# A change to a kernel

A Trainium2 kernel in raw Bass. Each change is traced through the code before it is run; then its result is given, and at the end why.

## The inputs

From the reference program:

~~~python
kernel_name = 'mk_decoder_postln_d1_seqx_r4_9c9e71'
~~~

The reference program's inputs, by name, type and shape:

~~~text
x: float32 [4, 512, 1024]
ctx_4096: float32 [4, 1601, 1024]
L0_attn_w_down: float32 [128, 1024]
L0_attn_b_down: float32 [128]
L0_attn_w_up: float32 [1024, 128]
L0_attn_b_up: float32 [1024]
L0_attn_gate1: float32 []
L0_attn_hy_in_w: float32 [552, 128]
L0_attn_hy_conv_w: float32 [288, 1, 7]
L0_attn_hy_conv_b: float32 [288]
L0_attn_hy_dt_bias: float32 [4]
L0_attn_hy_A_log: float32 [4]
L0_attn_hy_D: float32 [4]
L0_attn_hy_fcD_w: float32 [4, 256]
L0_attn_hy_norm_w: float32 [256]
L0_attn_hy_out_w: float32 [128, 256]
L0_xattn_Wq_d: float32 [1024, 128]
L0_xattn_W_qk: float32 [128, 1024]
L0_xattn_Wkv_d: float32 [1024, 64]
L0_xattn_Wv_u: float32 [64, 1024]
L0_ffn_gate_w: int32 [1024, 3584]
L0_ffn_gate_z: int32 [8, 3584]
L0_ffn_gate_s: float32 [8, 3584]
L0_ffn_up_w: int32 [1024, 3584]
L0_ffn_up_z: int32 [8, 3584]
L0_ffn_up_s: float32 [8, 3584]
L0_ffn_down_w: int32 [3584, 1024]
L0_ffn_down_z: int32 [28, 1024]
L0_ffn_down_s: float32 [28, 1024]
~~~

## The kernel

This version passes the check below. Parts that the changes do not touch are left out, as marked.

~~~python
import concourse.bass as bass
from concourse import mybir
from contextlib import ExitStack
F32 = mybir.dt.float32
F32R = mybir.dt.float32r
I32 = mybir.dt.int32
ALU = mybir.AluOpType
ACT = mybir.ActivationFunctionType
AX = mybir.AxisListType.X
P = 128
L, NB = 4, 512
TOK = L * NB
HID = 1024
KC = HID // P
QT = NB // P
NT = TOK // P
DM, DIN, DST, NH, HD, TAPS = 128, 256, 16, 4, 64, 7
CONV = DIN + 2 * DST
ZD = DIN + 2 * NH
RING = 4
INTER = 3584
NKV = 1601
LAT = 64
KCHUNK = [402, 400, 400, 399]
KSTART = [0, 402, 802, 1202]
CW = 402
CSTART = [0, 402, 804, NKV - CW]
NCH = L * len(CSTART)
CXR = 3
WINDOWS = (range(0, 3), range(3, 7), range(7, 8))
PAIR_BANK = (3, 4, 5, 3, 4, 5, 2, 3)
NXC = L * QT * CONV
NSZ = L * QT * DIN
KEYS_AT = 5
CN_STEPS = (6, 7)
NKT = -(-NKV // P)
KPAD = NKT * P
CN_TURNS = [range(0, 8), range(8, NKT)]
HEADS = 16
def keys_of(shared):
    out, at = {}, 0
    for name, n in (("kv", KPAD), ("wqk", HEADS * LAT), ("wv", HEADS * LAT),
                    ("wqs", 4 * LAT), ("cn", L * NKT * LAT)):
        out[name] = shared[:, at:at + n]
        at += n
    out["wqk"] = out["wqk"].rearrange("p (h e) -> p h e", e=LAT)
    out["wqs"] = out["wqs"].rearrange("p (j a e) -> p j a e", j=2, a=2)
    out["cn"] = out["cn"].rearrange("p (b t e) -> p b t e", b=L, e=LAT)
    return out
def mixer(nc, d, ctxT, wkv_in, wqd_in, wqk_in, wv_in, kvd, cq, ident, shared, x1):
    with ExitStack() as ctx:
        def sb(name, shape, dt=F32):
            return ctx.enter_context(nc.sbuf_tensor(name, shape, dt))
        def sem(name):
            return ctx.enter_context(nc.semaphore("a_" + name))
        T, V, S, G, Q = nc.tensor, nc.vector, nc.scalar, nc.gpsimd, nc.sync
        first, small = sem("first"), sem("small")
        xin, xres, stored = [sem("xin0"), sem("xin1")], [sem(f"xres{k}") for k in range(RING)], [sem(f"out{k}") for k in range(RING)]
        s_down, s_gelu, s_xmid = sem("down"), sem("gelu"), sem("xmid")
        s_clamp, s_aexp, s_gexp, s_ones, s_half, s_prep = (sem(n) for n in ("clamp", "aexp", "gexp", "ones", "half", "prep"))
        s_z, s_sz, s_dt = sem("z"), sem("sz"), sem("dt")
        s_abs, s_exp, s_ln, s_e1, s_decay_in, s_decay = (sem(n) for n in ("abs", "exp", "ln", "e1", "decay_in", "decay"))
# ... lines 63 to 119 left out
        ps = [ctx.enter_context(nc.psum_tensor(f"a_ps{k}", [P, 512], F32)) for k in range(8)]
# ... lines 121 to 126 left out
        MIXES = (3, 0, 1, 2)
        CHUNKS = [(l, b) for b in MIXES for l in reversed(range(L))]
        OUTS = MIXES
# ... lines 130 to 144 left out
            def residual(t):
                Q.dma_start(xr[:, t % RING, :], d["x"][t * P:(t + 1) * P, :]).then_inc(xres[t % RING], 16)
# ... lines 147 to 181 left out
            def channels_first(i, k):
                l, b = CHUNKS[k]
                T.wait_ge(s_xc, i * NT + k + 1)
                if k >= 2:
                    T.wait_ge(s_xst, i * NT + k - 1)
                else:
                    T.wait_ge(s_dt, (i + 1) * NT)
                for c in range(2):
                    ins = T.transpose(ps[k % 2][:, c * P:(c + 1) * P], xc[:, l, b, c * P:(c + 1) * P], ident[:, :])
                ins.then_inc(s_tr, 1)
            def x_fcd(i, k):
                l, b = CHUNKS[k]
                t = l * QT + b
                T.wait_ge(s_xst, i * NT + k + 1)
                for c in range(2):
                    ins = T.matmul(ps[2][:, t * NH:(t + 1) * NH], xst[:, c, t * P:(t + 1) * P], fcd[:, c, :],
                                   start=(c == 0), stop=(c == 1))
                return ins
            def context(window):
                for pair in WINDOWS[window]:
                    for j in (2 * pair, 2 * pair + 1):
                        T.wait_ge(s_cin[j % CXR], 16 * (j // CXR + 1))
                        for c in range(KC):
                            for z in range(2):
                                ins = T.matmul(ps[PAIR_BANK[pair]][z * LAT:(z + 1) * LAT, j % 2 * CW // 2:(j % 2 + 1) * CW // 2],
                                               wkv[:, c, :], cx[:, j % CXR, c, z * CW // 2:(z + 1) * CW // 2], start=(c == 0), stop=(c == KC - 1))
                        ins.then_inc(s_cmm, 1)
# ... lines 209 to 260 left out
            def up(t):
                if t >= 2:
                    T.wait_ge(s_res, 2 * (t - 1))
                for n in range(2):
                    ins = T.matmul(ps[2 * (t % 2) + n][:, :], u[:, t * P:(t + 1) * P], wup[:, n * 512:(n + 1) * 512],
                                   start=True, stop=True)
                ins.then_inc(s_up, 1)
            def turn_back(t):
                T.wait_ge(s_out, t + 1)
                for h in range(2):
                    if t:
                        T.wait_ge(s_xT, 2 * (t - 1) + h + 1)
                    for c in range(4):
                        ins = T.transpose(ps[4 + h][:, c * P:(c + 1) * P], xo[:, t % RING, (4 * h + c) * P:(4 * h + c + 1) * P], ident[:, :])
                    ins.then_inc(s_back, 1)
# ... lines 276 to 288 left out
            def turn_keys(k):
                T.wait_ge(s_kin, 32)
                T.wait_ge(s_pad, 1)
                if k:
                    T.wait_ge(s_cn, k)
                for t in CN_TURNS[k]:
                    ins = T.transpose(ps[7][:, (t - CN_TURNS[k][0]) * LAT:(t - CN_TURNS[k][0] + 1) * LAT],
                                      keys["kv"][0:LAT, t * P:(t + 1) * P], ident[0:LAT, 0:LAT])
                ins.then_inc(s_cnp, 1)
# ... lines 298 to 316 left out
            def keep_context(pair):
                S.wait_ge(s_cmm, 2 * pair + 2)
                if pair >= 2:
                    S.wait_ge(s_kvout[pair % 2], 64 * (pair // 2))
                S.copy(kv[:, pair % 2, :, :], ps[PAIR_BANK[pair]][:, 0:CW].rearrange("p (j k) -> p j k", j=2)).then_inc(s_cev, 1)
                S.wait_ge(s_cev, pair + 1)
                for j in (2 * pair, 2 * pair + 1):
                    for z in range(2):
                        seen = 4 * CW - NKV if j % 4 == 3 and z == 0 else 0
                        k0 = CSTART[j % 4] + z * CW // 2
                        S.dma_start(kvd[j // 4, :, k0 + seen:k0 + CW // 2],
                                    kv[z * LAT:(z + 1) * LAT, pair % 2, j % 2, seen:CW // 2]).then_inc(s_kvout[pair % 2], 16)
# ... lines 329 to 340 left out
                def channels_first(k):
                    l, b = CHUNKS[k]
                    t = l * QT + b
                    S.wait_ge(s_tr, i * NT + k + 1)
                    S.copy(xst[:, :, t * P:(t + 1) * P],
                           ps[k % 2][:, 0:2 * P].rearrange("p (c k) -> p c k", c=2)).then_inc(s_xst, 1)
# ... lines 347 to 353 left out
                def rms_norm(n):
                    b = OUTS[n]
                    S.wait_ge(s_yz, i * QT + n + 1)
                    for l in range(L):
                        ins = S.activation(sz[:, l, b, :], y[:, l, b, :], ACT.Square, accum_out=ss[:, b * L + l:b * L + l + 1])
                    ins.then_inc(s_sq, 1)
                    S.wait_ge(s_mean, i * QT + n + 1)
                    S.activation(rs[:, b * L:(b + 1) * L], rs[:, b * L:(b + 1) * L], ACT.Sqrt).then_inc(s_root, 1)
                def project_out(n):
                    b = OUTS[n]
                    if n == 0:
                        S.wait_ge(s_fcd, i + 1)
                    for z in range(2):
                        S.wait_ge(s_turn, i * 2 * QT + 2 * n + z + 1)
                        S.copy(xst_v[:, :, 2 * z:2 * z + 2, b, :],
                               ps[z][:, :].rearrange("p (c l k) -> p c l k", c=2, l=2)).then_inc(s_turned, 1)
                    S.wait_ge(s_proj, i * QT + n + 1)
                    S.copy(by_group(u[:, :])[:, :, b, :], ps[6 + n % 2][:, :].rearrange("p (l k) -> p l k", l=L)).then_inc(s_u, 1)
# ... lines 372 to 386 left out
            def std(t):
                S.wait_ge(s_var, t + 1)
                S.activation(rstd[:, t % RING:t % RING + 1], rstd[:, t % RING:t % RING + 1], ACT.Sqrt).then_inc(s_std, 1)
            def normalise(t):
                r = t % RING
                if t >= RING:
                    S.wait_ge(stored[r], 16 * (t // RING))
                S.wait_ge(s_nmr, t + 1)
                S.activation(xo[:, r, :], xr[:, r, :], ACT.Identity, bias=nmr[:, r:r + 1], scale=rstd[:, r:r + 1]).then_inc(s_out, 1)
                S.wait_ge(s_out, t + 1)
                S.dma_start(x1[t * P:(t + 1) * P, :], xo[:, r, :]).then_inc(stored[r], 16)
            def keep_turned(t):
                if t >= 2:
                    S.wait_ge(s_lat, t - 1)
                for h in range(2):
                    S.wait_ge(s_back, 2 * t + h + 1)
                    S.copy(xT[:, t % 2, 4 * h:4 * h + 4, :], ps[4 + h][:, :].rearrange("p (c k) -> p c k", c=4)).then_inc(s_xT, 1)
            def keep_latent(b):
                S.wait_ge(s_lat, QT * (b + 1))
                S.copy(cq[:, b * NB:(b + 1) * NB], ps[6 + b % 2][:, :]).then_inc(s_cq, 1)
            def keep_keys(k):
                S.wait_ge(s_cnp, k + 1)
                chunk = CN_TURNS[k]
                S.copy(keys["cn"][:, 0, chunk[0]:chunk[-1] + 1, :],
                       ps[7][:, 0:len(chunk) * LAT].rearrange("p (t e) -> p t e", e=LAT)).then_inc(s_cn, 1)
# ... lines 412 to 423 left out
        def vector():
            n = 0
            def own(ins):
                nonlocal n
                n += 1
                ins.then_inc(s_own, 1)
# ... lines 430 to 450 left out
            for i in range(2):
# ... lines 452 to 489 left out
                for t in range(L):
                    for lo, hi, i_c, half in ((0, t, t - 1, 0), (t + 1, L, t + 1, 1)):
                        for s in range(lo, hi):
                            V.tensor_tensor(mm[:, :, t, s, :], gg[:, :, i_c, s].unsqueeze(2).broadcast_to([P, QT, NH]),
                                            dt[:, s, :, half * NH:(half + 1) * NH], ALU.mult)
                V.wait_ge(s_fcd, i + 1)
                for t in range(L):
# ... lines 497 to 501 left out
                V.wait_ge(s_decay, i + 1)
                for t, s, r, half in ((2, 0, 1, 0), (3, 1, 2, 0), (3, 0, 1, 0), (1, 3, 2, 1), (0, 2, 1, 1), (0, 3, 1, 1)):
                    ins = V.tensor_tensor(mm[:, :, t, s, :], mm[:, :, t, s, :], da[:, r, :, half * NH:(half + 1) * NH], ALU.mult)
                own(ins)
                V.wait_ge(s_own, n)
                for t, s, r, half in ((3, 0, 2, 0), (0, 3, 2, 1)):
                    ins = V.tensor_tensor(mm[:, :, t, s, :], mm[:, :, t, s, :], da[:, r, :, half * NH:(half + 1) * NH], ALU.mult)
                ins.then_inc(s_weights, 1)
                V.wait_ge(s_weights, i + 1)
# ... lines 511 to 521 left out
                    V.tensor_tensor(y[:, :, b, :], y[:, :, b, :], sz[:, :, b, :], ALU.mult).then_inc(s_yz, 1)
                def rms_norm(k):
                    b = OUTS[k]
                    r = slice(b * L, (b + 1) * L)
                    V.wait_ge(s_sq, i * QT + k + 1)
                    V.tensor_scalar(rs[:, r], ss[:, r], 1.0 / DIN, 1e-5, ALU.mult, ALU.add).then_inc(s_mean, 1)
                    V.wait_ge(s_root, i * QT + k + 1)
                    own(V.reciprocal(rs[:, r], rs[:, r]))
                    V.wait_ge(s_own, n)
                    V.tensor_tensor(y[:, :, b, :], y[:, :, b, :], rs[:, r].unsqueeze(2).broadcast_to([P, L, DIN]),
                                    ALU.mult).then_inc(s_normed, 1)
                mix(OUTS[0])
                for k in range(1, QT):
                    mix(OUTS[k])
                    rms_norm(k - 1)
                rms_norm(QT - 1)
            V.wait_ge(s_u, 2 * QT)
            own(V.tensor_scalar(xmid[:, :], xmid[:, :], gates[:, 0:1], None, ALU.mult))
            V.wait_ge(s_own, n)
            V.scalar_tensor_tensor(out=u[:, :], in0=u[:, :], scalar=gates[:, 1:2], in1=xmid[:, :],
                                   op0=ALU.mult, op1=ALU.add).then_inc(s_mix, 1)
            def project(t):
                nonlocal n
                r = t % RING
                V.wait_ge(s_bup, t + 1)
                V.wait_ge(s_up, t + 1)
                for k in range(2):
                    sl = slice(k * 512, (k + 1) * 512)
                    V.scalar_tensor_tensor(out=xr[:, r, sl], in0=xr[:, r, sl], scalar=2.0, in1=ps[2 * (t % 2) + k][:, :],
                                           op0=ALU.mult, op1=ALU.add).then_inc(s_res, 1)
                for k in range(2):
                    V.wait_ge(s_res, 2 * t + k + 1)
                    own(V.bn_stats(stats[:, r, k, :], xr[:, r, k * 512:(k + 1) * 512]))
                V.wait_ge(s_own, n)
                if t >= RING:
                    V.wait_ge(s_out, t - RING + 1)
                own(V.bn_aggr(mv[:, r, :], stats[:, r, :, :].rearrange("p a b -> p (a b)")))
                V.wait_ge(s_own, n)
                V.tensor_scalar(rstd[:, r:r + 1], mv[:, r, 1:2], 1e-5, None, ALU.add).then_inc(s_var, 1)
            def normalise(t):
                r = t % RING
                V.wait_ge(s_std, t + 1)
                own(V.reciprocal(rstd[:, r:r + 1], rstd[:, r:r + 1]))
                V.wait_ge(s_own, n)
                V.tensor_scalar(nmr[:, r:r + 1], mv[:, r, 0:1], rstd[:, r:r + 1], -1.0,
                                ALU.mult, ALU.mult).then_inc(s_nmr, 1)
            for t in range(NT):
                project(t)
                if t:
                    normalise(t - 1)
            normalise(NT - 1)
        def gpsimd():
            G.wait_ge(s_half, 1)
            def first_weights():
                G.wait_ge(s_mix, 1)
                G.memset(keys["kv"][:, NKV:KPAD], 0.0).then_inc(s_pad, 1)
                G.wait_ge(s_early, 32)
                G.tensor_copy(keys["wqs"][:, 0, :, :], keys["wqk"][:, 0:1, :].broadcast_to([P, 2, LAT]))
            for t in range(NT):
                if t == KEYS_AT:
                    first_weights()
                G.wait_ge(xres[t % RING], 16 * (t // RING + 1))
                G.tensor_tensor(xr[:, t % RING, :], xr[:, t % RING, :], bup[:, :], ALU.add).then_inc(s_bup, 1)
        sync()
        tensor()
        scalar()
        vector()
        gpsimd()
        nc.all_engine_barrier()
NHEAD = L * HEADS
UNITS = QT
PAIRS = 2 * NHEAD
SCOL = [110, 512, 1136, 1536]
SIDE = [(110, 912, 0, 802), (1136, 1935, 802, NKV)]
GROUPS = [4, 4, 4, 1]
TURNS = [(0, 0), (0, 1), (0, 2), (1, 0), (1, 1), (1, 2), (0, 3)]
BY_ACT = [(0, 2, 3, 6), (0, 3, 6)]
BY_DVE = [(1, 4, 5), (1, 2, 4, 5)]
CN_AT = {(3, 2): (1, 0), (4, 2): (1, 1), (6, 2): (2, 0), (7, 2): (2, 1), (10, 2): (3, 0), (11, 2): (3, 1)}
NBLK = INTER // P
BLOCKS = [(n, j) for j in range(NBLK) for n in "gud"]
PER_BATCH = len(BLOCKS) // L
LN_AT = 2
def heads_blocks(g):
    b, h = g // HEADS, g % HEADS
    return range(b * PER_BATCH + min(2 * h, PER_BATCH), b * PER_BATCH + min(2 * h + 2, PER_BATCH))
def ring_events():
    out = [("project", 0, 0)]
    for g in range(NHEAD + 1):
        for q in range(UNITS):
            if q == 0 and g:
                out += [("turn", 2 * g - 1, e) for e in (3, 4, 5, 6)]
            elif g < NHEAD and q:
                out += [("turn", 2 * g + (q - 1) // 2, e) for e in {1: (0, 1, 2), 2: (3, 4, 5, 6), 3: (0, 1, 2)}[q]]
            if q == 1 and g % 2 and g < NHEAD - 1:
                out.insert(-1, ("project", g + 1, 0))
            if q == 3 and g and g % 2 == 0:
                out.append(("output", g // 2 - 1, 0))
            if (g, q) in CN_AT:
                out.append(("cn", *CN_AT[g, q]))
    return out
def attention(nc, d, kvd, cq, ident, shared, raw, wint, x1, x2):
    with ExitStack() as ctx:
        def sb(name, shape, dt=F32):
            return ctx.enter_context(nc.sbuf_tensor(name, shape, dt))
        def sem(name):
            return ctx.enter_context(nc.semaphore("b_" + name))
        T, V, S, G, Q = nc.tensor, nc.vector, nc.scalar, nc.gpsimd, nc.sync
        kin = [sem(f"kin{b}") for b in range(L)]
        yin, stored = [sem("yin0"), sem("yin1")], [sem("stored0"), sem("stored1")]
        s_zero, s_kh0, s_kl0, s_kh, s_kl = (sem(n) for n in ("zero", "kh0", "kl0", "kh", "kl"))
        s_cnp, s_cn = sem("cn_ps"), sem("cn")
        s_q, s_qh, s_ql = sem("q"), sem("qh"), sem("ql")
        s_sa, s_sb, s_ma, s_mb, s_nm, s_ex = (sem(n) for n in ("sa", "sb", "max_a", "max_b", "nm", "ex"))
        s_tr, s_pa, s_pd, s_pv, s_ot = (sem(n) for n in ("tr", "p_act", "p_dve", "pv", "ot"))
        s_sm, s_rd, s_oc, s_op, s_yo, s_ya = (sem(n) for n in ("sm", "rd", "ot_copy", "out_ps", "yo", "ya"))
        s_own, s_var, s_std, s_nmr, s_norm = sem("vector_own"), sem("var"), sem("std"), sem("nmr"), sem("norm")
        s_rin, s_sub, s_cast = [sem("raw0"), sem("raw1")], sem("sub"), sem("cast")
        s_wout = [sem("wint0"), sem("wint1")]
        keys = keys_of(shared)
        wqk, wv, cn = (keys[n] for n in ("wqk", "wv", "cn"))
        y = [sb(f"b_y{j}", [P, QT, HID]) for j in range(2)]
        kvs = [keys["kv"], sb("b_kv1", [P, KPAD])]
        kh = [sb(f"b_kh{j}", [P, KPAD], F32R) for j in range(2)]
        kl = [sb(f"b_kl{j}", [P, KPAD], F32R) for j in range(2)]
        qs = [sb(f"b_qs{j}", [P, 2, NB], F32R) for j in range(2)]
        pr_all = sb("b_pr", [P, UNITS * KPAD])
        pt_all = sb("b_pt", [P, 2 * NKT * 2 * P])
        ot = sb("b_ot", [P, NB])
        yo = sb("b_yo", [P, 2, QT, 2 * LAT])
        rw = [sb(f"b_rw{j}", [P, HID], I32) for j in range(2)]
        rz = [sb(f"b_rz{j}", [P, HID], I32) for j in range(2)]
        mx = sb("b_mx", [P, 2])
        nm = sb("b_nm", [P, 2])
        den = sb("b_den", [P, 2, QT, 2])
        rd = sb("b_rd", [P, 2, QT])
        stats = sb("b_stats", [P, QT, 2, 6])
        mv = sb("b_mv", [P, QT, 2])
        rstd = sb("b_rstd", [P, QT])
        nmr = sb("b_nmr", [P, QT])
        sc = ctx.enter_context(nc.psum_tensor("b_sc", [P, 4 * 512], F32))
        tp = [ctx.enter_context(nc.psum_tensor(f"b_tp{k}", [P, 512], F32)) for k in range(3)]
        po = ctx.enter_context(nc.psum_tensor("b_po", [P, 512], F32))
        pr = [pr_all[:, q * KPAD:(q + 1) * KPAD] for q in range(UNITS)]
        pt = [pt_all[:, j * NKT * 2 * P:(j + 1) * NKT * 2 * P].rearrange("p (t e) -> p t e", t=NKT) for j in range(2)]
        x1_v = x1.rearrange("(b q p) f -> b p q f", b=L, p=P)
        x2_v = x2.rearrange("(b q p) f -> b p q f", b=L, p=P)
        EVENTS = ring_events()
        AT = {ev: n for n, ev in enumerate(EVENTS)}
        PER_HEAD = [len(BY_ACT[0]) + len(BY_ACT[1]), len(BY_DVE[0]) + len(BY_DVE[1])]
        def bank(ev):
            return tp[AT[ev] % 3]
        def copied(eng, pi, e):
            s = pi % 2
            if e in BY_ACT[s]:
                eng.wait_ge(s_pa, pi // 2 * PER_HEAD[0] + s * len(BY_ACT[0]) + BY_ACT[s].index(e) + 1)
            else:
                eng.wait_ge(s_pd, pi // 2 * PER_HEAD[1] + s * len(BY_DVE[0]) + BY_DVE[s].index(e) + 1)
        def bank_free(eng, ev):
            if AT[ev] >= 3:
                kind, g, e = EVENTS[AT[ev] - 3]
                if kind == "turn":
                    copied(eng, g, e)
                elif kind == "project":
                    eng.wait_ge(s_ql, g + 2)
                elif kind == "cn":
                    eng.wait_ge(s_cn, 2 * (g - 1) + e + 1)
                else:
                    eng.wait_ge(s_yo, g + 1)
        def sync():
            def load(i):
                if i < len(BLOCKS):
                    n, j = BLOCKS[i]
                    if i >= 2:
                        Q.wait_ge(s_wout[i % 2], 16 * (i // 2))
                    Q.dma_start(rw[i % 2][:, :], raw[n + "w"][j, :, :]).then_inc(s_rin[i % 2], 16)
                    Q.dma_start(rz[i % 2][:, :], raw[n + "z"][j:j + 1, :].broadcast_to([P, HID])).then_inc(s_rin[i % 2], 16)
            def block(i):
                n, j = BLOCKS[i]
                Q.wait_ge(s_cast, i + 1)
                Q.dma_start(wint[n][j, :, :], rw[i % 2][:, :].bitcast(F32)).then_inc(s_wout[i % 2], 16)
                load(i + 2)
            def batch_out(b):
                Q.wait_ge(s_norm, QT * (b + 1))
                Q.dma_start(x2_v[b, :, :, :], y[b % 2][:, :, :]).then_inc(stored[b % 2], 16)
                if b + 2 < L:
                    Q.wait_ge(stored[b % 2], 16)
                    load_residual(b + 2)
            def load_residual(b):
                Q.dma_start(y[b % 2][:, :, :], x1_v[b, :, :, :]).then_inc(yin[b % 2], 16)
            def load_keys(b):
                for z in range(2):
                    Q.dma_start(kvs[b % 2][z * LAT:(z + 1) * LAT, 0:NKV], kvd[b, :, :]).then_inc(kin[b], 16)
# ... lines 715 to 721 left out
            for b in range(L):
                for i in range(b * PER_BATCH, (b + 1) * PER_BATCH):
                    block(i)
                    if i == 8:
                        Q.wait_ge(s_kl, 1)
                        Q.wait_ge(s_cnp, 2)
                        load_keys(3)
                    if b and i == b * PER_BATCH + PER_BATCH - 4:
                        batch_out(b - 1)
            batch_out(L - 1)
            for k in range(2):
                Q.wait_ge(stored[k], 16 * L // 2)
                Q.wait_ge(s_wout[k], 16 * len(BLOCKS) // 2)
        def tensor():
            def turn_latent(b, k):
                ev = ("cn", b, k)
                T.wait_ge(kin[b], 32)
                bank_free(T, ev)
                chunk = CN_TURNS[k]
                for t in chunk:
                    ins = T.transpose(bank(ev)[:, (t - chunk[0]) * LAT:(t - chunk[0] + 1) * LAT],
                                      kvs[b % 2][0:LAT, t * P:(t + 1) * P], ident[0:LAT, 0:LAT])
                ins.then_inc(s_cnp, 1)
            def project(g):
                ev = ("project", g, 0)
                bank_free(T, ev)
                b, h = g // HEADS, g % HEADS
                T.matmul(bank(ev)[:, :], wqk[:, h:h + 2, :].rearrange("p a e -> p (a e)"), cq[:, b * NB:(b + 1) * NB],
                         start=True, stop=True).then_inc(s_q, 1)
            def scores(g, q):
                u, b = g * UNITS + q, g // HEADS
                for half in range(2):
                    if u:
                        T.wait_ge(s_ex, 2 * u - 1 + half)
                    else:
                        T.wait_ge(s_kl0, half + 1)
                    for n in (2 * half, 2 * half + 1):
                        w = KCHUNK[n] + KCHUNK[n] % 2
                        for z, k in enumerate((kh, kl)):
                            ins = T.matmul(sc[:, SCOL[n]:SCOL[n] + w], qs[g // 2 % 2][:, g % 2, q * P:(q + 1) * P],
                                           k[b % 2][:, KSTART[n]:KSTART[n] + w], start=(z == 0), stop=(z == 1))
                    ins.then_inc(s_sb if half else s_sa, 1)
            def turn(pi, e):
                ev = ("turn", pi, e)
                z, k = TURNS[e]
                bank_free(T, ev)
                u = 2 * pi + z
                T.wait_ge(s_ex, 2 * (2 * pi + 1) + 2 if k == 3 else 2 * u + 1 + (k > 0))
                n = 0
                for z in ((0, 1) if k == 3 else (z,)):
                    for c in range(4 * k, 4 * k + GROUPS[k]):
                        ins = T.transpose(bank(ev)[:, n * P:(n + 1) * P], pr[(2 * pi + z) % UNITS][:, c * P:(c + 1) * P], ident[:, :])
                        n += 1
                ins.then_inc(s_tr, 1)
            def weigh(pi, part):
                b, s = pi // 2 // HEADS, pi % 2
                if part == 0:
                    if pi >= 2:
                        T.wait_ge(s_ot, pi // 2)
                    copied(T, pi, 6)
                    copied(T, pi, 5)
                    if b and pi // 2 % HEADS == 0 and s == 0:
                        T.wait_ge(s_cn, 2 * b)
                for t in (range(0, 7), range(7, NKT))[part]:
                    z = t % 2
                    ins = T.matmul(po[z * LAT:(z + 1) * LAT, s * 256:(s + 1) * 256], cn[:, b, t, :], pt[s][:, t, :],
                                   start=(t < 2), stop=(t >= NKT - 2))
                if part == 1:
                    ins.then_inc(s_pv, 1)
            def output(j):
                ev = ("output", j, 0)
                T.wait_ge(s_ot, 2 * j + 2)
                bank_free(T, ev)
                n = j % (HEADS // 2)
                for q in range(QT):
                    ins = T.matmul(bank(ev)[:, q * P:(q + 1) * P], ot[:, q * P:(q + 1) * P],
                                   wv[:, n * P:(n + 1) * P], start=True, stop=True)
                ins.then_inc(s_op, 1)
            project(0)
            for g in range(NHEAD + 1):
                for q in range(UNITS):
                    if g < NHEAD:
                        if q == 0:
                            T.wait_ge(s_ql, g + 1)
                            if g == 0:
                                T.wait_ge(s_zero, 2)
                            elif g % HEADS == 0:
                                T.wait_ge(s_kl, g // HEADS)
                        scores(g, q)
                    if q == 0 and g:
                        for e in (3, 4, 5, 6):
                            turn(2 * g - 1, e)
                        weigh(2 * g - 2, 1)
                    if q == 1 and g < NHEAD:
                        turn(2 * g, 0)
                        turn(2 * g, 1)
                        if g % 2 and g < NHEAD - 1:
                            project(g + 1)
                        turn(2 * g, 2)
                    if q == 1:
                        if g:
                            weigh(2 * g - 1, 0)
                    if q == 2:
                        if g < NHEAD:
                            for e in (3, 4, 5, 6):
                                turn(2 * g, e)
                        if (g, q) in CN_AT:
                            turn_latent(*CN_AT[g, q])
                        if g:
                            weigh(2 * g - 1, 1)
                    if q == 3:
                        if g < NHEAD:
                            for e in (0, 1, 2):
                                turn(2 * g + 1, e)
                        if g and g % 2 == 0:
                            output(g // 2 - 1)
                        if g < NHEAD:
                            weigh(2 * g, 0)
        def scalar():
            for half, (lo, hi, k0, k1) in enumerate(SIDE):
                S.copy(kh[0][:, k0:k1], kvs[0][:, k0:k1]).then_inc(s_kh0, 1)
            def project(g):
                ps = bank(("project", g, 0))
                S.wait_ge(s_q, g // 2 + 1)
                S.copy(qs[g // 2 % 2][0:LAT, 0, :], ps[0:LAT, :]).then_inc(s_qh, 1)
                S.copy(qs[g // 2 % 2][LAT:P, 1, :], ps[LAT:P, :]).then_inc(s_qh, 1)
            def turn(pi, e):
                z, k = TURNS[e]
                if e not in BY_ACT[pi % 2]:
                    return
                ev = ("turn", pi, e)
                S.wait_ge(s_tr, 7 * pi + e + 1)
                if e == 0 and pi >= 2:
                    S.wait_ge(s_pv, pi - 1)
                if k == 3:
                    S.copy(pt[pi % 2][:, 12, :], bank(ev)[:, 0:2 * P]).then_inc(s_pa, 1)
                else:
                    S.copy(pt[pi % 2][:, 4 * k:4 * k + 4, z * P:(z + 1) * P],
                           bank(ev)[:, :].rearrange("p (t e) -> p t e", e=P)).then_inc(s_pa, 1)
            def out_latent(g):
                S.wait_ge(s_pv, 2 * g + 2)
                if g >= 2 and g % 2 == 0:
                    S.wait_ge(s_op, g // 2)
                S.copy(ot[g % 2 * LAT:(g % 2 + 1) * LAT, :], po[0:LAT, :]).then_inc(s_oc, 1)
            def std(b):
                S.wait_ge(s_var, b + 1)
                S.activation(rstd[:, :], rstd[:, :], ACT.Sqrt).then_inc(s_std, 1)
            project(0)
            for g in range(NHEAD + 1):
                for q in range(UNITS):
                    u = g * UNITS + q
                    late = {0: (2 * g - 1, 3, (6,)), 1: (2 * g, 0, (2,)), 2: (2 * g, 3, (6,)), 3: (2 * g + 1, 0, ())}[q]
                    pi, e, rest = late
                    if 0 <= pi < PAIRS and (g < NHEAD or q == 0):
                        turn(pi, e)
                    if g < NHEAD:
                        if q == 0 and g >= 2:
                            S.wait_ge(s_rd, g - 1)
                        if u >= UNITS:
                            S.wait_ge(s_tr, 7 * ((u - UNITS) // 2) + 7)
                        S.wait_ge(s_nm, u + 1)
                        for half, (lo, hi, k0, k1) in enumerate(SIDE):
                            S.activation(pr[q][:, k0:k1], sc[:, lo:hi], ACT.Exp, bias=nm[:, u % 2:u % 2 + 1],
                                         scale=0.125, accum_out=den[:, g % 2, q, half:half + 1]).then_inc(s_ex, 1)
                    if q == 1 and g % 2 and g < NHEAD - 1:
                        project(g + 1)
                    if 0 <= pi < PAIRS and (g < NHEAD or q == 0):
                        for e in rest:
                            turn(pi, e)
                    if q == 2 and g:
                        out_latent(g - 1)
                    if q == 3 and g % HEADS == LN_AT + 2 and g > HEADS:
                        std(g // HEADS - 1)
            std(L - 1)
            for k in range(QT):
                S.wait_ge(s_nmr, L)
                if k % 2:
                    S.activation(y[1][:, k, :], y[1][:, k, :], ACT.Identity, bias=nmr[:, k:k + 1], scale=rstd[:, k:k + 1]).then_inc(s_norm, 1)
        def vector():
            own = 0
            for t in (kh[0], kl[0], kh[1], kl[1]):
                ins = V.memset(t[:, NKV:KPAD].bitcast(F32), 0.0)
            ins.then_inc(s_zero, 1)
            def low_keys(half):
                at = (slice(None), slice(*SIDE[half][2:]))
                V.wait_ge(s_kh0, half + 1)
                V.tensor_tensor(kl[0][at], kvs[0][at], kh[0][at].bitcast(F32), ALU.subtract).then_inc(s_kl0, 1)
            def keep_latent(b, k):
                chunk = CN_TURNS[k]
                V.wait_ge(s_cnp, 2 * (b - 1) + k + 1)
                V.tensor_copy(cn[:, b, chunk[0]:chunk[-1] + 1, :],
                              bank(("cn", b, k))[:, 0:len(chunk) * LAT].rearrange("p (t e) -> p t e", e=LAT)).then_inc(s_cn, 1)
            def project(g):
                ps = bank(("project", g, 0))
                q = qs[g // 2 % 2]
                V.wait_ge(s_qh, g + 1)
                V.tensor_tensor(q[LAT:P, 0, :], ps[0:LAT, :], q[0:LAT, 0, :].bitcast(F32), ALU.subtract).then_inc(s_ql, 1)
                V.wait_ge(s_qh, g + 2)
                V.tensor_tensor(q[0:LAT, 1, :], ps[LAT:P, :], q[LAT:P, 1, :].bitcast(F32), ALU.subtract).then_inc(s_ql, 1)
            def turn(pi, e):
                z, k = TURNS[e]
                if e not in BY_DVE[pi % 2]:
                    return
                V.wait_ge(s_tr, 7 * pi + e + 1)
                if e == 1 and pi >= 2:
                    V.wait_ge(s_pv, pi - 1)
                V.tensor_copy(pt[pi % 2][:, 4 * k:4 * k + 4, z * P:(z + 1) * P],
                              bank(("turn", pi, e))[:, :].rearrange("p (t e) -> p t e", e=P)).then_inc(s_pd, 1)
            def sums(g):
                V.wait_ge(s_ex, (g + 1) * UNITS * 2)
                if g >= 2 and g % 2 == 0:
                    V.wait_ge(s_yo, g // 2)
                V.tensor_tensor(rd[:, g % 2, :], den[:, g % 2, :, 0], den[:, g % 2, :, 1], ALU.add).then_inc(s_sm, 1)
                V.wait_ge(s_sm, g + 1)
                V.reciprocal(rd[:, g % 2, :], rd[:, g % 2, :]).then_inc(s_rd, 1)
            def out_latent(g):
                V.wait_ge(s_oc, g + 1)
                h = slice(g % 2 * LAT, (g % 2 + 1) * LAT)
                V.tensor_tensor(ot[h, :], po[LAT:P, :], ot[h, :], ALU.add).then_inc(s_ot, 1)
            def output(j):
                V.wait_ge(s_op, j + 1)
                V.wait_ge(s_rd, 2 * j + 2)
                if j >= 2:
                    V.wait_ge(s_ya, j - 1)
                V.tensor_tensor(yo[:, j % 2, :, :].rearrange("p q (h e) -> p q h e", h=2),
                                bank(("output", j, 0))[:, :].rearrange("p (q h e) -> p q h e", q=QT, h=2),
                                rd[:, :, :].rearrange("p h q -> p q h").unsqueeze(3).broadcast_to([P, QT, 2, LAT]), ALU.mult).then_inc(s_yo, 1)
            def statistics(b, q, c):
                nonlocal own
                if q == 0 and c == 0:
                    V.wait_ge(s_ya, HEADS // 2 * (b + 1))
                V.bn_stats(stats[:, q, c, :], y[b % 2][:, q, c * 512:(c + 1) * 512]).then_inc(s_own, 1)
                own += 1
            def variance(b):
                nonlocal own
                V.wait_ge(s_own, own)
                for q in range(QT):
                    ins = V.bn_aggr(mv[:, q, :], stats[:, q, :, :].rearrange("p a b -> p (a b)"))
                ins.then_inc(s_own, 1)
                own += 1
                V.wait_ge(s_own, own)
                V.tensor_scalar(rstd[:, :], mv[:, :, 1], 1e-5, None, ALU.add).then_inc(s_var, 1)
            def factors(b):
                nonlocal own
                V.wait_ge(s_std, b + 1)
                V.reciprocal(rstd[:, :], rstd[:, :]).then_inc(s_own, 1)
                own += 1
                V.wait_ge(s_own, own)
                V.scalar_tensor_tensor(out=nmr[:, :], in0=mv[:, :, 0], scalar=-1.0, in1=rstd[:, :],
                                       op0=ALU.mult, op1=ALU.mult).then_inc(s_nmr, 1)
            def norm_piece(g, q):
                b, h = g // HEADS - 1, g % HEADS
                if b < 0:
                    return
                if LN_AT <= h < LN_AT + 2:
                    statistics(b, 2 * (h - LN_AT) + q // 2, q % 2)
                elif h == LN_AT + 2 and q == 1:
                    variance(b)
                elif h == LN_AT + 3 and q == 1:
                    factors(b)
            low_keys(0)
            project(0)
            low_keys(1)
            V.memset(kvs[1][:, NKV:KPAD], 0.0)
            for q in range(UNITS):
                ins = V.memset(pr[q][:, NKV:KPAD], 0.0)
            ins.then_inc(s_zero, 1)
            for g in range(NHEAD + 1):
                for q in range(UNITS):
                    u = g * UNITS + q
                    if g < NHEAD:
                        if u:
                            V.wait_ge(s_nm, u)
                        for half, (lo, hi, k0, k1) in enumerate(SIDE):
                            V.wait_ge(s_sb if half else s_sa, u + 1)
                            V.tensor_reduce(mx[:, half:half + 1], sc[:, lo:hi], AX, ALU.max).then_inc(s_mb if half else s_ma, 1)
                        if u >= 2:
                            V.wait_ge(s_ex, 2 * (u - 1))
                        V.wait_ge(s_mb, u + 1)
                        V.tensor_scalar(nm[:, u % 2:u % 2 + 1], mx[:, 0:1], mx[:, 1:2], -0.125, ALU.max, ALU.mult).then_inc(s_nm, 1)
                    pi, es = {0: (2 * g - 1, (4, 5)), 1: (2 * g, (1,)), 2: (2 * g, (4, 5)), 3: (2 * g + 1, (1, 2))}[q]
                    if 0 <= pi < PAIRS and (g < NHEAD or q == 0):
                        for e in es:
                            turn(pi, e)
                    if (g, q) in CN_AT:
                        keep_latent(*CN_AT[g, q])
                    if q == 0 and g:
                        sums(g - 1)
                    if q == 1 and g % 2 and g < NHEAD - 1:
                        project(g + 1)
                    if q == 2 and g:
                        out_latent(g - 1)
                    if q == 3 and g and g % 2 == 0:
                        output(g // 2 - 1)
                    if g < NHEAD:
                        norm_piece(g, q)
            for q in range(QT):
                for c in range(2):
                    statistics(L - 1, q, c)
            variance(L - 1)
            factors(L - 1)
            V.wait_ge(s_nmr, L)
            for k in (0, 2):
                V.tensor_scalar(y[1][:, k, :], y[1][:, k, :], rstd[:, k:k + 1], nmr[:, k:k + 1], ALU.mult, ALU.add).then_inc(s_norm, 1)
        def gpsimd():
            def split_keys(b):
                if b >= 2:
                    G.wait_ge(s_sb, UNITS * HEADS * (b - 1))
                G.wait_ge(kin[b], 32)
                G.tensor_copy(kh[b % 2][:, 0:NKV], kvs[b % 2][:, 0:NKV]).then_inc(s_kh, 1)
                G.wait_ge(s_kh, b)
                G.tensor_tensor(kl[b % 2][:, 0:NKV], kvs[b % 2][:, 0:NKV], kh[b % 2][:, 0:NKV].bitcast(F32), ALU.subtract).then_inc(s_kl, 1)
            def output(j):
                b, h = 2 * j // HEADS, 2 * j % HEADS
                if h == 0:
                    G.wait_ge(yin[b % 2], 16 * (b // 2 + 1))
                G.wait_ge(s_yo, j + 1)
                yh = y[b % 2][:, :, h * LAT:(h + 2) * LAT]
                G.tensor_tensor(yh, yh, yo[:, j % 2, :, :], ALU.add).then_inc(s_ya, 1)
            def normalise(b):
                G.wait_ge(s_nmr, b + 1)
                for k in range(QT):
                    G.tensor_scalar(y[b % 2][:, k, :], y[b % 2][:, k, :], rstd[:, k:k + 1], nmr[:, k:k + 1],
                                    ALU.mult, ALU.add).then_inc(s_norm, 1)
            def prepare(i):
                G.wait_ge(s_rin[i % 2], 32 * (i // 2 + 1))
                G.tensor_tensor(rw[i % 2][:, :], rw[i % 2][:, :], rz[i % 2][:, :], ALU.subtract).then_inc(s_sub, 1)
                G.wait_ge(s_sub, i + 1)
                G.tensor_copy(rw[i % 2][:, :].bitcast(F32R), rw[i % 2][:, :]).then_inc(s_cast, 1)
            G.wait_ge(s_zero, 2)
            split_keys(1)
            for g in range(NHEAD):
                if g and g % 2 == 0:
                    output(g // 2 - 1)
                if g % HEADS == LN_AT + 4 and g > HEADS:
                    normalise(g // HEADS - 1)
                if g % HEADS == 1 and 1 <= g // HEADS <= 2:
                    split_keys(g // HEADS + 1)
                for i in heads_blocks(g):
                    prepare(i)
            output(NHEAD // 2 - 1)
        sync()
        tensor()
        scalar()
        vector()
        gpsimd()
        nc.all_engine_barrier()
NI = INTER // P
HALF = TOK // 2
HT = HALF // P
NB2 = HALF // 512
XR = 4
STEPS = [(x, lag) for x, lag in zip(
    "u0 d6 g4 u1 d7 g5 u2 d0 g6 u3 g7 d1 g0 d2 u4 g1 d3 u5 g2 d4 u6 g3 d5 u7".split(),
    (0, 3, 1, 0, 3, 1, 0, 2, 1, 0, 1, 2, 0, 2, 0, 0, 2, 0, 0, 2, 0, 0, 2, 0))]
PERIODS = NI + 3
KEPT = 4
ADDED = [f"{n}{k}" for n in "ug" for k in range(1, KEPT)]
EVICTED = [f"{n}{k}" for n in "ug" for k in range(KEPT)]
def ffn(nc, d, wint, x2, y_out):
    with ExitStack() as ctx:
        def sb(name, shape, dt=F32):
            return ctx.enter_context(nc.sbuf_tensor(name, shape, dt))
        def sem(name):
            return ctx.enter_context(nc.semaphore("c_" + name))
        T, V, S, G, Q = nc.tensor, nc.vector, nc.scalar, nc.gpsimd, nc.sync
        small = sem("small")
        xin, stored = [sem(f"xin{k}") for k in range(XR)], [sem(f"out{k}") for k in range(XR)]
        s_w = {n: [sem(f"w_{n}{k}") for k in range(2)] for n in "gud"}
        s_p = {n: sem("p_" + n) for n in "gud"}
        s_a = {n: sem("a_" + n) for n in "gud"}
        s_e, s_add, s_silu, s_h, s_hh, s_hl = (sem(n) for n in ("evicted", "added", "silu", "h", "hh", "hl"))
        s_turn, s_xh, s_xl, s_acc_v, s_acc_g = (sem(n) for n in ("turn", "xh", "xl", "acc_v", "acc_g"))
        s_back, s_own, s_var, s_std, s_nmr, s_out = (sem(n) for n in ("back", "vector_own", "var", "std", "nmr", "normalised"))
        ident = sb("c_ident", [P, P])
        sd = sb("c_sd", [P, KC, NI])
        sgu = sb("c_sgu", [P, 2 * KC, NI])
        xs = sb("c_xs", [P, XR, HID])
        xh = sb("c_xh", [P, KC, HALF], F32R)
        xl = sb("c_xl", [P, KC, HALF], F32R)
        acc = sb("c_acc", [P, KC, HALF])
        w = {n: [sb(f"c_{n}w_int{j}", [P, HID], F32R) for j in range(2)] for n in "gud"}
        part = {n: [sb(f"c_sum_{n}{j}", [P, HALF]) for j in range(2)] for n in "gu"}
        scaled = [sb(f"c_scaled{j}", [P, HALF]) for j in range(2)]
        sg = sb("c_sg", [P, HALF])
        h = sb("c_h", [P, HALF])
        hh = [sb(f"c_hh{j}", [P, HALF], F32R) for j in range(2)]
        hl = [sb(f"c_hl{j}", [P, HALF], F32R) for j in range(2)]
        stats = sb("c_stats", [P, XR, 2, 6])
        mv = sb("c_mv", [P, XR, 2])
        rstd = sb("c_rstd", [P, XR])
        nmr = sb("c_nmr", [P, XR])
        pair = [ctx.enter_context(nc.psum_tensor(f"c_ps{k}", [P, HALF], F32)) for k in range(4)]
        x2_v = x2.rearrange("(f t p) n -> f t p n", f=2, p=P)
        out_v = y_out.rearrange("(f t p) n -> f t p n", f=2, p=P)
        SEQ = [[(p, x, p - lag) for p in range(PERIODS) for x, lag in STEPS if 0 <= p - lag < NI] for f in range(2)]
        SLOT = {(x, j): n for n, (p, x, j) in enumerate(SEQ[0])}
        def consumed(eng, f, x, j):
            n, k = x[0], int(x[1])
            t = f * NI + j
            if x in EVICTED:
                eng.wait_ge(s_e, t * len(EVICTED) + EVICTED.index(x) + 1)
            elif n == "d":
                eng.wait_ge(s_a[n], t * KC + k + 1)
            else:
                eng.wait_ge(s_a[n], t * (KC - KEPT) + k - KEPT + 1)
        def scale(x, j):
            n, k = x[0], int(x[1])
            return sd[:, k, j:j + 1] if n == "d" else sgu[:, "gu".index(n) * KC + k, j:j + 1]
        def sync():
            Q.dma_start(ident[:, :], d["ident"]).then_inc(small, 16)
            Q.dma_start(sd[:, :, :], d["sd"]).then_inc(small, 16)
            Q.dma_start(sgu[:, :, :], d["gus"]).then_inc(small, 16)
            def load(n, t):
                if t < 2 * NI:
                    if t >= 2:
                        Q.wait_ge(s_p[n], (t - 1) * KC)
                    Q.dma_start(w[n][t % 2][:, :].bitcast(F32), wint[n][t % NI, :, :]).then_inc(s_w[n][t % 2], 16)
            for f in range(2):
                for t in range(HT):
                    if t >= XR:
                        Q.wait_ge(s_turn, 2 * (f * HT + t - XR + 1))
                    elif f:
                        Q.wait_ge(stored[t % XR], 16 * (HT // XR))
                    Q.dma_start(xs[:, t % XR, :], x2_v[f, t]).then_inc(xin[t % XR], 16)
                if f == 0:
# ... lines 1148 to 1203 left out
        def scalar():
            S.wait_ge(small, 48)
            def evict(f, x, j):
                n, k = x[0], int(x[1])
                t = f * NI + j
                if k == 0:
                    if t >= 2:
                        S.wait_ge(s_silu if n == "g" else s_h, t - 1)
                    dst = part[n][t % 2]
                else:
                    m = t * len(ADDED) + ADDED.index(x)
                    if m >= 2:
                        S.wait_ge(s_add, m - 1)
                    dst = scaled[m % 2]
                S.wait_ge(s_p[n], t * KC + k + 1)
                S.activation(dst[:, :], pair[SLOT[x, j] % 4][:, :], ACT.Identity, scale=scale(x, j)).then_inc(s_e, 1)
            def silu(f, j):
                t = f * NI + j
                if t:
                    S.wait_ge(s_h, t)
                S.wait_ge(s_a["g"], (t + 1) * (KC - KEPT))
                S.activation(sg[:, :], part["g"][t % 2][:, :], ACT.Silu).then_inc(s_silu, 1)
            def high(f, j):
                t = f * NI + j
                if t >= 2:
                    S.wait_ge(s_p["d"], (t - 1) * KC)
                S.wait_ge(s_h, t + 1)
                S.copy(hh[t % 2][:, :], h[:, :]).then_inc(s_hh, 1)
            for f in range(2):
                for k in range(2 * HT):
                    t, g = k // 2, k % 2
                    S.wait_ge(s_turn, f * 2 * HT + k + 1)
                    S.copy(xh[:, 4 * g:4 * g + 4, t * P:(t + 1) * P],
                           pair[k % 4][:, 0:512].rearrange("p (c k) -> p c k", c=4)).then_inc(s_xh, 1)
                for p in range(PERIODS):
                    for x, lag in STEPS:
                        if x in EVICTED and p < NI:
                            evict(f, x, p)
                        if x == "g7" and 0 <= p - 1 < NI:
                            silu(f, p - 1)
                        if x == "g1" and 0 <= p - 1 < NI:
                            high(f, p - 1)
                for t in range(HT + 1):
                    if t < HT:
                        S.wait_ge(s_var, f * HT + t + 1)
                        S.activation(rstd[:, t % XR:t % XR + 1], rstd[:, t % XR:t % XR + 1], ACT.Sqrt).then_inc(s_std, 1)
                    if t:
                        r = (t - 1) % XR
                        if t > XR:
                            S.wait_ge(stored[r], 16 * (f * (HT // XR) + (t - 1) // XR))
                        S.wait_ge(s_nmr, f * HT + t)
                        S.activation(xs[:, r, :], pair[r][:, :], ACT.Identity, bias=nmr[:, r:r + 1],
                                     scale=rstd[:, r:r + 1]).then_inc(s_out, 1)
# ... lines 1257 to 1314 left out
            def add(f, x, j):
                n, k = x[0], int(x[1])
                t = f * NI + j
                m = t * len(ADDED) + ADDED.index(x)
                total = part[n][t % 2][:, :]
                if k > 1:
                    G.wait_ge(s_add, m)
                G.wait_ge(s_e, t * len(EVICTED) + EVICTED.index(x) + 1)
                G.tensor_tensor(total, total, scaled[m % 2][:, :], ALU.add).then_inc(s_add, 1)
            def hidden(f, j):
                t = f * NI + j
                if t:
                    G.wait_ge(s_hl, t)
                    G.wait_ge(s_hh, t)
                G.wait_ge(s_silu, t + 1)
                G.wait_ge(s_a["u"], (t + 1) * (KC - KEPT))
                G.tensor_tensor(h[:, :], sg[:, :], part["u"][t % 2][:, :], ALU.mult).then_inc(s_h, 1)
            def low(f, j):
                t = f * NI + j
                if t >= 2:
                    G.wait_ge(s_p["d"], (t - 1) * KC)
                G.wait_ge(s_hh, t + 1)
                G.tensor_tensor(hl[t % 2][:, :], h[:, :], hh[t % 2][:, :].bitcast(F32), ALU.subtract).then_inc(s_hl, 1)
# ... lines 1338 to 1356 left out
def network(nc, d, out):
    x1 = nc.dram_tensor("x1", [TOK, HID], F32).ap()
    x2 = nc.dram_tensor("x2", [TOK, HID], F32).ap()
    kvd = nc.dram_tensor("kvd", [L, LAT, NKV], F32).ap()
    wint = {n: nc.dram_tensor("wint_" + n, [INTER // P, P, HID], F32).ap() for n in "gud"}
    raw = {n + z: d["c_" + n + z] for n in "gud" for z in "wz"}
    with nc.sbuf_tensor("cq", [P, TOK], F32) as cq, nc.sbuf_tensor("ident", [P, P], F32) as ident, \
            nc.sbuf_tensor("shared", [P, NXC + 2 * NSZ], F32) as shared:
        mixer(nc, {k[2:]: v for k, v in d.items() if k[:2] == "a_"}, d["b_ctxT"], d["b_wkv"], d["b_wqd"],
              d["b_wqk"], d["b_wv"], kvd, cq, ident, shared, x1)
        attention(nc, {k[2:]: v for k, v in d.items() if k[:2] == "b_"}, kvd, cq, ident, shared, raw, wint, x1, x2)
    ffn(nc, {k[2:]: v for k, v in d.items() if k[:2] == "c_"}, wint, x2, out)
# ... lines 1369 to 1405 left out
def kernel(**inputs):
# ... lines 1407 to 1410 left out
    for name, a in layouts(inputs).items():
        arrays[f"in_{name}"] = a
        d[name] = nc.dram_tensor(f"in_{name}", a.shape, mybir.dt.from_np(a.dtype), kind="ExternalInput").ap()
    for k in "abc":
        d[f"{k}_ident"] = d["ident"]
    out = nc.dram_tensor("out_0_dram", (TOK, HID), F32, kind="ExternalOutput").ap()
# ... lines 1417 to 1420 left out
~~~

## The check

Each version is built for the chip and then run in the instruction-level simulator with its race detector on. The run must end, and the outputs must be finite and agree with the reference within bounds. A version can fail by a data race, a semaphore race, a deadlock, NaN or inf, wrong values, a read of memory that it has not written, or a refusal by the build. The simulator fills memory that was never written with NaN and refuses most reads of bytes that still belong to an earlier tile.

## Change 1, to the kernel above

~~~diff
--- before.py
+++ after.py
@@ -611,14 +611,15 @@
         for q in range(UNITS):
             if q == 0 and g:
                 out += [("turn", 2 * g - 1, e) for e in (3, 4, 5, 6)]
+                if g % 2 and g >= 3:
+                    out.append(("output", (g - 3) // 2, 0))
             elif g < NHEAD and q:
                 out += [("turn", 2 * g + (q - 1) // 2, e) for e in {1: (0, 1, 2), 2: (3, 4, 5, 6), 3: (0, 1, 2)}[q]]
             if q == 1 and g % 2 and g < NHEAD - 1:
                 out.insert(-1, ("project", g + 1, 0))
-            if q == 3 and g and g % 2 == 0:
-                out.append(("output", g // 2 - 1, 0))
             if (g, q) in CN_AT:
                 out.append(("cn", *CN_AT[g, q]))
+    out.append(("output", NHEAD // 2 - 1, 0))
     return out
 def attention(nc, d, kvd, cq, ident, shared, raw, wint, x1, x2):
     with ExitStack() as ctx:
@@ -811,6 +812,8 @@
                     if q == 0 and g:
                         for e in (3, 4, 5, 6):
                             turn(2 * g - 1, e)
+                        if g % 2 and g >= 3:
+                            output((g - 3) // 2)
                         weigh(2 * g - 2, 1)
                     if q == 1 and g < NHEAD:
                         turn(2 * g, 0)
@@ -833,10 +836,9 @@
                         if g < NHEAD:
                             for e in (0, 1, 2):
                                 turn(2 * g + 1, e)
-                        if g and g % 2 == 0:
-                            output(g // 2 - 1)
                         if g < NHEAD:
                             weigh(2 * g, 0)
+            output(NHEAD // 2 - 1)
         def scalar():
             for half, (lo, hi, k0, k1) in enumerate(SIDE):
                 S.copy(kh[0][:, k0:k1], kvs[0][:, k0:k1]).then_inc(s_kh0, 1)
@@ -993,6 +995,8 @@
                         if u:
                             V.wait_ge(s_nm, u)
                         for half, (lo, hi, k0, k1) in enumerate(SIDE):
+                            if half and q == 3 and g:
+                                out_latent(g - 1)
                             V.wait_ge(s_sb if half else s_sa, u + 1)
                             V.tensor_reduce(mx[:, half:half + 1], sc[:, lo:hi], AX, ALU.max).then_inc(s_mb if half else s_ma, 1)
                         if u >= 2:
@@ -1005,16 +1009,16 @@
                             turn(pi, e)
                     if (g, q) in CN_AT:
                         keep_latent(*CN_AT[g, q])
+                    if q == 0 and g % 2 and g >= 3:
+                        output((g - 3) // 2)
                     if q == 0 and g:
                         sums(g - 1)
                     if q == 1 and g % 2 and g < NHEAD - 1:
                         project(g + 1)
-                    if q == 2 and g:
-                        out_latent(g - 1)
-                    if q == 3 and g and g % 2 == 0:
-                        output(g // 2 - 1)
                     if g < NHEAD:
                         norm_piece(g, q)
+            out_latent(NHEAD - 1)
+            output(NHEAD // 2 - 1)
             for q in range(QT):
                 for c in range(2):
                     statistics(L - 1, q, c)
@@ -1051,8 +1055,8 @@
             G.wait_ge(s_zero, 2)
             split_keys(1)
             for g in range(NHEAD):
-                if g and g % 2 == 0:
-                    output(g // 2 - 1)
+                if g % 2 and g >= 3:
+                    output((g - 3) // 2)
                 if g % HEADS == LN_AT + 4 and g > HEADS:
                     normalise(g // HEADS - 1)
                 if g % HEADS == 1 and 1 <= g // HEADS <= 2:
~~~

### Trace

1. The diff, hunk by hunk.
- `ring_events`: `("output", (g-3)//2, 0)` now follows `("turn", 2g-1, 6)` at q == 0 of odd g >= 3. The entry at q == 3 of even g is gone, and one for j = 31 ends the list. This shifts `AT`, hence the `tp` banks.
- `tensor`: `output((g-3)//2)` goes between the four turns and `weigh(2g-2, 1)`; the last output follows the loop.
- `vector`, reduce loop: `out_latent(g-1)` runs at q == 3 between the two `tensor_reduce`s. It touches `po`, `ot`, `s_oc`, `s_ot`.
- `vector`, below: `output` runs at q == 0 before `sums`; the old calls go; the tail gets `out_latent(63)` and `output(31)`. It touches `yo`, `rd`, `s_yo`.
- `gpsimd`: `output` runs at odd g >= 3, touching `y`, `yo`, `s_ya`.

2. Call counts. NHEAD = 64. Odd g from 3 to 63 gives j = 0..30 and the tail gives 31: 32 outputs in each of tensor, vector, gpsimd and the list. `out_latent` in vector runs for g = 1..63 (arguments 0..62) plus 63 after the loop, 64 in all. Scalar still makes 64, the last at (64, 2). The counts agree.

3. Does the tensor order equal `EVENTS`? For g = 3 the list has turn(5,3..6), output 0, turn(6,0), turn(6,1), project 4, turn(6,2), turn(6,3..6), cn(1,0), turn(7,0..2). Project 4 lands there through `out.insert(-1, ...)`. Tensor runs q == 0 turns, output, then `turn(2g,0)`, `turn(2g,1)`, `project`, `turn(2g,2)`, the four turns, `turn_latent`, and three turns. At g = 64 there are turn(127,3..6) and then output 31. These match.

4. Bank reuse around output j, with g = 2j+3. Output's third predecessor is turn(2g-1,4), in `BY_DVE[1]`; vector copies it at (g,0) before calling `output`. Turn(2g,0) follows turn(2g-1,5), also vector. Turn(2g,1) follows turn(2g-1,6), copied by scalar at (g,0). Project g+1 follows output j and waits `s_yo >= j+1`, which vector gives at (g,0). Turn(2g,2) follows turn(2g,0); turn(2g,3) follows turn(2g,1); turn(2g,4) follows the project and waits `s_ql >= (g+1)+2`, reached by `project(g+1)` at (g,1). At g = 63 there is no project, so turn(126,2) takes the `s_yo` wait. Output 31 follows turn(127,4), copied at (64,0).

5. Even g, where an entry was removed: turn(2g+1,0..2) is followed directly by turn(2g+1,3). Its third predecessor is turn(2g+1,0), copied by scalar at (g,3) before its exp. With a cn event at (4,2), turn(9,2) has cn as third predecessor and waits `s_cn`, incremented by `keep_latent` at (4,2). No copy sits behind its own wait.

6. Can the later `out_latent` deadlock? At (g,3) vector has reduced half 0 and then waits `s_oc >= g`. Scalar's `out_latent(g-1)` is at (g,2) and waits `s_pv >= 2g`, from `weigh(2g-1,1)` at tensor (g,2). That follows turn(2g,3..6), whose copies vector and scalar make at (g,2). None needs vector's (g,3). Tensor's `weigh(2g,0)` at (g,3) waits `s_ot >= g`, now given between the reduces; both score halves were issued earlier and need only exps of (g,2). The intervening turn(2g+1,0..2) needs banks copied at (g,2). First trip g = 1: `weigh(2,0)` waits `s_ot >= 1`, from `out_latent(0)` at (1,3). No cycle.

7. Is `po` safe while vector reads it later? Semaphore waits guard the bank: scalar finishes `po[0:LAT]` and raises `s_oc`; vector then reads `po[LAT:P]`. After `weigh(2g-1,1)`, tensor's next write of `po` is `weigh(2g,0)`, behind `T.wait_ge(s_ot, pi // 2)`, value g. The Trainium skill's PSUM page makes it an error for two engines to access the same bank and quadrant at once, so this wait is the one that matters, and it is intact.

8. `ot`. Output j waits `s_ot >= 2j+2`; `out_latent(2j+1)` is vector's at (2j+2,3), before tensor needs it at (2j+3,0). For overwriting, scalar's `out_latent(2j+2)` is at (2j+3,2) with `S.wait_ge(s_op, g // 2)`, value j+1, and tensor's output is at (2j+3,0), before that. For j = 0: `out_latent(2)` at (3,2), output at (3,0). If the output had come after q == 2 this would hang; it does not. The odd half is written at (2j+4,2), after that same scalar wait.

9. `rd` and `sums`. `sums(2)` at (3,0) waits `s_yo >= 1`. Is output 0 ahead of it in vector? Yes: the added `output((g - 3) // 2)` stands directly above `sums(g - 1)`. Output j needs `s_rd >= 2j+2`, from `sums(2j+1)` at (2j+2,0). `rd[:,0]` is overwritten only by `sums(2j+2)`, behind `V.wait_ge(s_yo, g // 2)`; `rd[:,1]` by `sums(2j+3)`, later on the same queue after that wait. Scalar's `s_rd >= g-1` at (g,0) for `den` is met by `sums(g-2)` at (g-1,0), whose preceding output needs nothing from scalar's (g,0). At the tail, output 31 needs `s_rd >= 64`, given by `sums(63)` at (64,0).

10. The interrupted reduction pair. `mx[:,0:1]` is not touched by `out_latent`, and `nm` still waits `s_mb >= u+1` from the second reduce. Vector is strict FIFO, and the first reduce now has a further instruction between it and `nm`. Score banks stay apart: half 0 is columns 110..911, half 1 is 1136..1934. Next-unit scores still wait for `s_ex`, which follows `s_nm`.

11. `yo`, `y` and gpsimd. Vector output j waits `s_ya >= j-1`; gpsimd output j-2 is at its g = 2j-1. `statistics(0,...)` at (18,0) waits `s_ya >= 8`; output 7 is at g = 17 in both engines, and in gpsimd it precedes `split_keys(2)`. Batch 1: output 15 at g = 33, statistics at 34, `s_ya >= 16`. Tail: `statistics(3,...)` waits 32, following output 31 on vector and gpsimd. In gpsimd output 8 is at g = 19, `normalise(0)` at g = 22 on `y[0]`, output 16 at g = 35 behind `yin[0] >= 32`.

12. Could gpsimd be held before an output? Its `prepare` calls need sync loads. Sync stops at i == 8 for `s_cnp >= 2`, tensor (4,2); up to there vector only issues output 0, with no `s_ya` wait. Sync stops at i = 38 for `s_norm >= 4`; `normalise(0)` comes at gpsimd g = 22 before `prepare(33)`, and its `s_nmr` comes from vector (21,1), where output 9 needs only `s_ya >= 8`. Part of sync is left out, but the change moves no load.

13. Tail: `weigh(127,0)` at (64,1) waits `s_ot >= 63`, given at (63,3). `weigh(127,1)` gives `s_pv` = 128, scalar copies, vector's `out_latent(63)` gives `s_ot` = 64, tensor's output 31 gives `s_op` = 32, and vector's output follows. The chain is acyclic.

14. Weighing: operands and shapes are those of the old calls, so no new legality question appears. The riskiest move is `out_latent` later in vector, with `po` read while tensor approaches `weigh(2g,0)`; `T.wait_ge(s_ot, pi // 2)` closes it. The tightest liveness point, `sums` against output, is closed by placement. The forecast is a pass.

Verdict before the run: it passes the check (chance of passing: 93 in 100).

### Result

The version passed the check. It also gave the right result on a Trainium2 chip.

## Why change 1 passed

A near version deadlocked:

~~~text
DeadlockException: Deadlock detected!
simulate(): machine quiescent with 31 timeline(s) still parked — deadlock:
  core 0 I-13387: parked on SemWait { wait: SyncWait { sync_type: semaphore, id: 194, ant_name: Some("b_nm"), wait_mode: sem_ge_imm, wait_value: Some(14), wait_reg: None }, receive_overhead_ns: 8 }
  core 0 I-15831: parked on SemWait { wait: SyncWait { sync_type: semaphore, id: 205, ant_name: Some("b_yo"), wait_mode: sem_ge_imm, wait_value: Some(1), wait_reg: None }, receive_overhead_ns: 7 }
[cut]
~~~

From that version to this one:

~~~diff
--- before.py
+++ after.py
@@ -1010,10 +1010,10 @@
                     if (g, q) in CN_AT:
                         keep_latent(*CN_AT[g, q])
+                    if q == 0 and g % 2 and g >= 3:
+                        output((g - 3) // 2)
                     if q == 0 and g:
                         sums(g - 1)
                     if q == 1 and g % 2 and g < NHEAD - 1:
                         project(g + 1)
-                    if q == 0 and g % 2 and g >= 3:
-                        output((g - 3) // 2)
                     if g < NHEAD:
                         norm_piece(g, q)
~~~

The easiest break was vector's own order at (3, 0). There `sums(2)` runs `V.wait_ge(s_yo, g // 2)`, value 1, before it overwrites `rd[:, 0]`. The only increment of `s_yo` to 1 is `output(0)`, also on vector, so `output((g - 3) // 2)` must stand above `sums(g - 1)`. It does.

The near version had the same call below `sums`. Its message shows `b_yo` parked at wait value 1, the value of that wait: vector could never reach the call that would meet it. Tensor's `bank_free` for project 4 and gpsimd's `output(0)` wait for the same value, and would be held by the same missing increment. The `b_nm` wait at 14 fits the same stop. Vector had issued `nm` for u = 12, making 13, and unit (3, 1) is u = 13. The waiter is likely scalar's `S.wait_ge(s_nm, u + 1)`. The deciding rule comes from the code and the message: a wait whose only increment lies later on the same in-order queue never ends.

The other moved calls hold too. `weigh(2g, 0)` waits `s_ot >= g`, now given at (g, 3), before it writes `po` again. Scalar's `out_latent(2j+2)` waits `s_op >= j+1`, given by tensor's output at (2j+3, 0).

The trace in hindsight. The forecast was right. Step 9 decided it: it named the added `output((g - 3) // 2)` directly above `sums(g - 1)`, with `s_yo >= 1` at (3, 0), exactly what the near version breaks. The counts in steps 2 to 13 recount correctly.

Step 8's aside "If the output had come after q == 2 this would hang" holds, though the step does not show why. Behind turn(7,0..2) at (3, 3) tensor's output would need turn(7,0) copied by scalar, which is held in `out_latent(2)`. Placed first in q == 3 it would avoid that cycle but meet another. With vector's `output(0)` kept at (3, 0), vector waits `s_op >= 1` there, while tensor's `scores(3, 2)` needs exps that wait for vector's `nm` of (3, 1). With vector's call moved later too, `sums(2)` waits for ever, as in the near version. Neither place was run. Step 12 leaned partly on left-out sync lines. The simulator pass settles its liveness doubts and that of step 6; the chip result was right as well.

To carry over. When a call that increments a semaphore moves to another slot of an engine's loop, check that it still stands above every wait on that semaphore in the same engine's queue whose count needs that increment, at the first trip where that wait is live.
